# A change to a kernel

A Trainium2 kernel in raw Bass. Each change is traced through the code before it is run; then its result is given, and at the end why.

## The kernel

This version passes the check below.

~~~python
from contextlib import ExitStack
import concourse.bass as bass
from concourse import mybir
F32 = mybir.dt.float32
F32R = mybir.dt.float32r
I32 = mybir.dt.int32
ALU = mybir.AluOpType
ACT = mybir.ActivationFunctionType
P = 128
FIELDS, E = 40, 64
HALVES = 2
COUPLES = FIELDS // 2
STEPS = COUPLES
CHUNK = 512
QRING, STAGES, WRING, PRING = 6, 7, 4, 3
GATHER_LEAD = STAGES - 1
SUM_LAG = 2
W_LEAD = 3
TOWER_GATHERS = 4
POOL_SPLITS = 8
def pair_index(i, j):
    return i * (2 * FIELDS - 1 - i) // 2 + (j - i - 1)
def plan_units():
    units = []
    for J in range(STEPS - 1):
        units += [(J, [(m, 2 * J + 1), (m, 2 * J + 2)]) for m in range(J + 1)]
    last = STEPS - 1
    units += [(last, [(m + 1, FIELDS - 1), (m, FIELDS - 1)]) for m in range(COUPLES - 2, -1, -2)]
    return units
def tower_kernel(nc, dense_ctx, ids, tables, W_top1, b_top1, W_top2, b_top2, W_top3, param, out):
    B, CTX = dense_ctx.shape
    H1, H2 = W_top1.shape[1], W_top2.shape[1]
    PAIRS = param.shape[1]
    HB = B // HALVES
    BLOCKS = HB // P
    CHUNKS = HB // CHUNK
    M1, M2 = H1 // P, H2 // P
    UNITS = plan_units()
    NU = len(UNITS)
    NT = 2 * NU
    UPG = 32
    GROUPS = -(-NU // UPG)
    first_of_step = {}
    units_of_step = {}
    for u, (J, _) in enumerate(UNITS):
        first_of_step.setdefault(J, u)
        units_of_step[J] = units_of_step.get(J, 0) + 1
    last_tile_of_q = {}
    for u, (_, tiles) in enumerate(UNITS):
        for t, (m, j) in enumerate(tiles):
            last_tile_of_q[j] = 2 * u + t
    def is_single(m, j):
        return 2 * m + 1 == j
    FIRST_COUPLES = [range(2), range(5)]
    turn_in = [{}, {}]
    for J in range(STEPS - 2):
        n = units_of_step[J]
        turn_in[0][first_of_step[J] + n - (1 if J < 6 else 2 if J < 8 else 5)] = J + 2
    for J in range(2, STEPS - 3):
        turn_in[1][first_of_step[J]] = J + 3
    q_hi_in, q_lo_in = [{}, {}], [{}, {}]
    for h in range(HALVES):
        turn_slot = {F: u for u, F in turn_in[h].items()}
        at = lo = -1
        for k in range(1, FIELDS):
            step = (k - 1) // 2
            first = first_of_step[step]
            if k // 2 not in FIRST_COUPLES[h] or k > QRING:
                at = max(at, turn_slot.get(k // 2, 0), first - (7 if k % 2 else 4),
                         first_of_step[step - 2] if step > 2 else 0)
                assert at < first
            q_hi_in[h].setdefault(at, []).append(k)
            for piece in range(CHUNKS):
                lo = max(lo, min(at + 1 + piece, first - 1) if at >= 0 else -1)
                q_lo_in[h].setdefault(lo, []).append((k, piece))
    def q_order(h, k):
        return h * (FIELDS - 1) + max(k - 1, 0)
    DVE_SPLITS = [u < first_of_step[POOL_SPLITS] for u in range(NU)] + [u < W_LEAD for u in range(NU)]
    ctx = ExitStack()
    with ctx:
        def sb(name, shape, dt=F32):
            return ctx.enter_context(nc.sbuf_tensor(name, shape, dt))
        def psum(name, shape):
            return ctx.enter_context(nc.psum_tensor(name, shape, F32))
        def sem(name):
            return ctx.enter_context(nc.semaphore(name))
        idx = sb("idx", [P, B // P, FIELDS], I32)
        stage = sb("stage", [P, STAGES, BLOCKS, 2, E])
        pT = sb("pT", [P, COUPLES, HB])
        q = sb("q", [P, QRING, HB], F32R)
        w_raw = sb("w_raw", [P, WRING, 4 * E])
        w_split = sb("w_split", [P, WRING, 2, 4 * E], F32R)
        prod = sb("prod", [P, PRING, 2, HB])
        zs = sb("zs", [P, GROUPS, HB])
        sel = sb("sel", [P, 62])
        sel_single = sb("sel_single", [P, 62])
        ident = sb("ident", [P, P])
        ctx_rows = sb("ctx_rows", [P, B // P, 32])
        zeros = sb("zeros", [32, H1])
        b1 = sb("b1", [P, M1])
        b2 = sb("b2", [P, M2])
        w3 = sb("w3", [P, M2])
        MLP_COUPLE = 8
        y_sb = pT[0:1, 8, :]
        h2 = pT[:, 9:11, :]
        h1 = pT[:, 11:15, :]
        w2 = pT[:, 15, 0:M1 * H2].rearrange("p (k n) -> p k n", n=H2)
        w1 = pT[:, 16:20, :].rearrange("p a b -> p (a b)")[:, 0:GROUPS * H1].rearrange(
            "p (g n) -> p g n", n=H1)
        w1_rows = nc.dram_tensor("w1_rows", [GROUPS * P, H1], F32, kind="Internal").ap()
        T = [psum(f"T{i}", [P, HB]) for i in range(2)]
        turn = psum("turn", [P, HB])
        z = psum("z", [P, CHUNKS, CHUNK])
        ids_in = sem("ids_in")
        consts_in = sem("consts_in")
        consts_made = sem("consts_made")
        zeroed = sem("zeroed")
        ident_made = sem("ident_made")
        gathered = [sem(f"gathered{i}") for i in range(STAGES)]
        turned = sem("turned")
        p_ready = sem("p_ready")
        q_hi_ready = sem("q_hi_ready")
        q_lo_ready = sem("q_lo_ready")
        w_in = [sem(f"w_in{i}") for i in range(WRING)]
        w_hi_ready = sem("w_hi_ready")
        w_lo_dve = sem("w_lo_dve")
        w_lo_pool = sem("w_lo_pool")
        T_ready = sem("T_ready")
        prod_ready = sem("prod_ready")
        summed = sem("summed")
        z_out = sem("z_out")
        w1_placed = sem("w1_placed")
        tower_in = sem("tower_in")
        layer_done = sem("layer_done")
        layer_out = sem("layer_out")
        y_out = sem("y_out")
        block = ctx.enter_context(nc.Block())
        TOWER_BLOCKS = CHUNKS * (M1 + M2 + 1)
        W1_DMAS = (STEPS - 1) * STEPS // 2 + COUPLES + 1 + 4
        def wait_w_lo(eng, U):
            n = sum(DVE_SPLITS[:U + 1])
            if DVE_SPLITS[U]:
                eng.wait_ge(w_lo_dve, n)
            else:
                eng.wait_ge(w_lo_pool, U + 1 - n)
        w_counts = {}
        total = [0] * WRING
        for U in range(HALVES * NU):
            total[U % WRING] += 32 if UNITS[U % NU][0] < STEPS - 1 else 64
            w_counts[U] = total[U % WRING]
        def tower_bank(n):
            return T[n // 2 % 2][:, CHUNK * (n % 2):CHUNK * (n % 2 + 1)]
        def as_loaded(ap, J):
            return ap if J == STEPS - 1 else ap.rearrange("p (i j e) -> p i j e", j=2, i=2)
        def as_split(ap, J):
            return ap if J == STEPS - 1 else ap.rearrange("p (j i e) -> p i j e", j=2, i=2)
        @block.sync
        def _(sp):
            sp.dma_start(idx[:, :, :], ids.rearrange("(c p) f -> p c f", p=P)).then_inc(ids_in, 16)
            def load_weights(U):
                J, tiles = UNITS[U % NU]
                s = U % WRING
                if U >= WRING:
                    wait_w_lo(sp, U - WRING)
                for half in (0, E):
                    dst = w_raw[half:half + E, s, :]
                    if J < STEPS - 1:
                        m = tiles[0][0]
                        at, step = pair_index(2 * m, 2 * J + 1), FIELDS - 2 - 2 * m
                        src = bass.AP(param.tensor, at * E,
                                      [[PAIRS * E, E], [step * E, 2], [1, 2 * E]])
                        sp.dma_start(dst.rearrange("p (i x) -> p i x", i=2), src).then_inc(w_in[s], 16)
                    else:
                        for t, (m, j) in enumerate(tiles):
                            at, step = pair_index(2 * m, j), FIELDS - 2 - 2 * m
                            src = bass.AP(param.tensor, at * E,
                                          [[PAIRS * E, E], [step * E, 2], [1, E]])
                            sp.dma_start(dst[:, 2 * E * t:2 * E * (t + 1)].rearrange(
                                "p (i e) -> p i e", i=2), src).then_inc(w_in[s], 16)
            def place_w1(u):
                J, tiles = UNITS[u]
                g, v = divmod(u, UPG)
                s, par = divmod(v, 2)
                row = g * P + 64 * par + 2 * s
                if J < STEPS - 1:
                    m = tiles[0][0]
                    step = FIELDS - 2 - 2 * m
                    src = bass.AP(W_top1.tensor, pair_index(2 * m, 2 * J + 1) * H1,
                                  [[H1, 2], [step * H1, 2], [1, H1]])
                    dst = bass.AP(w1_rows.tensor, row * H1, [[32 * H1, 2], [H1, 2], [1, H1]])
                    sp.dma_start(dst, src).then_inc(w1_placed, 16)
                else:
                    for t, (m, j) in enumerate(tiles):
                        step = FIELDS - 2 - 2 * m
                        src = bass.AP(W_top1.tensor, pair_index(2 * m, j) * H1, [[step * H1, 2], [1, H1]])
                        sp.dma_start(w1_rows[row + 32 * t:row + 32 * t + 2, :], src).then_inc(w1_placed, 16)
            def load_tower(h):
                if h == 0:
                    sp.wait_ge(w1_placed, 16 * W1_DMAS)
                sp.wait_ge(prod_ready, h * NT + NT - 20 + 6)
                sp.dma_start(w1, w1_rows.rearrange("(g p) n -> p g n", p=P)).then_inc(tower_in, 16)
                sp.dma_start(w2, W_top2.rearrange("(k p) n -> p k n", p=P)).then_inc(tower_in, 16)
            for U in range(HALVES * NU):
                load_weights(U)
                if U < NU:
                    place_w1(U)
                if U == WRING:
                    base = (GROUPS - 1) * P
                    used = NU % UPG
                    sp.dma_start(w1_rows[base + used:base + used + CTX, :],
                                 W_top1[PAIRS:PAIRS + CTX, :]).then_inc(w1_placed, 16)
                    sp.wait_ge(zeroed, 1)
                    for quad in range(4):
                        a = base + 32 * quad + used + (CTX if quad == 0 else 0)
                        n = base + 32 * (quad + 1) - a
                        sp.dma_start(w1_rows[a:a + n, :], zeros[0:n, :]).then_inc(w1_placed, 16)
                if U == NU + W_LEAD - 1:
                    load_tower(0)
            load_tower(1)
        @block.gpsimd
        def _(pool):
            pool.wait_ge(ids_in, 16)
            def gather(a, n):
                h, F = divmod(a, COUPLES)
                c, x = divmod(n, 2)
                if a >= STAGES and n == 0:
                    pool.wait_ge(turned, a - STAGES + 1)
                pool.indirect_dma_start(
                    out=stage[:, a % STAGES, c, x, :], out_offset=None, in_=tables[2 * F + x][:, :],
                    in_offset=bass.IndirectOffsetOnAxis(ap=idx[:, h * BLOCKS + c, 2 * F + x:2 * F + x + 1], axis=0),
                ).then_inc(gathered[a % STAGES], 16)
            def split_lo(U):
                J = UNITS[U % NU][0]
                s = U % WRING
                pool.wait_ge(w_hi_ready, U + 1)
                pool.tensor_tensor(as_split(w_split[:, s, 1, :], J), as_loaded(w_raw[:, s, :], J),
                                   as_split(w_split[:, s, 0, :], J).bitcast(F32), ALU.subtract).then_inc(w_lo_pool, 1)
            for n in range(2 * BLOCKS):
                gather(0, n)
            pool.wait_ge(ident_made, 1)
            pool.affine_select(out=ident[:, :], in_=ident[:, :], compare_op=ALU.not_equal, fill=1.0,
                               base=0, pattern=[[-1, P]], channel_multiplier=1).then_inc(ident_made, 1)
            for a in range(1, GATHER_LEAD):
                for n in range(2 * BLOCKS):
                    gather(a, n)
            n_of_couple, done = 2 * BLOCKS, 0
            BEHIND = (POOL_SPLITS + 3 - GATHER_LEAD) * n_of_couple
            todo = [(a, n) for a in range(GATHER_LEAD, HALVES * COUPLES) for n in range(2 * BLOCKS)]
            for U in range(HALVES * NU):
                h, u = divmod(U, NU)
                J = UNITS[u][0]
                n, k = units_of_step[J], u - first_of_step[J]
                if U + W_LEAD < HALVES * NU and not DVE_SPLITS[U + W_LEAD]:
                    split_lo(U + W_LEAD)
                if h == 0:
                    upto = min(J * n_of_couple + n_of_couple * (k + 1) // n,
                               BEHIND + max(0, 7 * (u - first_of_step[POOL_SPLITS]) // 4))
                else:
                    upto = (STEPS + TOWER_GATHERS) * n_of_couple + 3 * (u + 1) // 2
                while done < min(upto, len(todo)):
                    gather(*todo[done])
                    done += 1
                if U == NU - 1:
                    while done < (STEPS + TOWER_GATHERS) * n_of_couple:
                        gather(*todo[done])
                        done += 1
        @block.scalar
        def _(act):
            with nc.allow_non_contiguous_dma(reason="biases and the last layer, 1024 values"):
                act.dma_start(b1[:, :], b_top1.rearrange("(m p) -> p m", p=P)).then_inc(consts_in, 16)
                act.dma_start(b2[:, :], b_top2.rearrange("(m p) -> p m", p=P)).then_inc(consts_in, 16)
                act.dma_start(w3[:, :], W_top3.rearrange("(m p) o -> p (m o)", p=P)).then_inc(consts_in, 16)
            act.wait_ge(zeroed, 4)
            used = NU % UPG
            act.dma_start(ctx_rows[:, :, used:used + CTX],
                          dense_ctx.rearrange("(c p) x -> p c x", p=P)).then_inc(consts_in, 16)
            def split_hi(U):
                J = UNITS[U % NU][0]
                s = U % WRING
                act.wait_ge(w_in[s], w_counts[U])
                if U >= WRING:
                    act.wait_ge(T_ready, 2 * (U - WRING) + 2)
                act.copy(as_split(w_split[:, s, 0, :], J), as_loaded(w_raw[:, s, :], J)).then_inc(w_hi_ready, 1)
            def take_couple(h, F):
                act.wait_ge(turned, h * COUPLES + F + 1)
                if h and F == 0:
                    act.wait_ge(prod_ready, h * NT)
                if h and F == MLP_COUPLE:
                    act.wait_ge(y_out, 16 * h)
                act.copy(pT[:, F, :], turn[:, :]).then_inc(p_ready, 1)
            def take_q_hi(h, k):
                Q, side = q_order(h, k), E * (k % 2)
                act.wait_ge(p_ready, h * COUPLES + k // 2 + 1)
                if Q >= QRING:
                    hh, kk = divmod(Q - QRING, FIELDS - 1)
                    act.wait_ge(T_ready, hh * NT + last_tile_of_q[kk + 1] + 1)
                act.copy(q[side:side + E, Q % QRING, :], pT[side:side + E, k // 2, :]).then_inc(q_hi_ready, 1)
            def take_first(h, F):
                take_couple(h, F)
                for k in q_hi_in[h][-1]:
                    if k // 2 == F:
                        take_q_hi(h, k)
            def take_z(h, g):
                G = h * GROUPS + g
                act.wait_ge(summed, h * NU + min(UPG * (g + 1), NU))
                if h:
                    act.wait_ge(layer_done, TOWER_BLOCKS * h)
                act.copy(zs[:, g, 0:CHUNK], z[:, 0, :]).then_inc(z_out, 1)
                act.copy(zs[0:64, g, CHUNK:HB], z[64:P, 1, :]).then_inc(z_out, 1)
                act.copy(zs[64:P, g, CHUNK:HB], z[0:64, 1, :]).then_inc(z_out, 1)
            def tower(h):
                n = TOWER_BLOCKS * h
                def step(f):
                    nonlocal n
                    act.wait_ge(layer_done, n + 1)
                    f(tower_bank(n)).then_inc(layer_out, 1)
                    n += 1
                if h == 0:
                    act.wait_ge(consts_in, 64)
                for c in range(CHUNKS):
                    cols = slice(CHUNK * c, CHUNK * (c + 1))
                    for m in range(M1):
                        step(lambda t: act.activation(h1[:, m, cols], t, ACT.Relu, bias=b1[:, m:m + 1]))
                        F = c * M1 + m + 1
                        if h + 1 < HALVES and F in FIRST_COUPLES[h + 1]:
                            take_first(h + 1, F)
                for c in range(CHUNKS):
                    cols = slice(CHUNK * c, CHUNK * (c + 1))
                    for m in range(M2):
                        step(lambda t: act.activation(h2[:, m, cols], t, ACT.Relu, bias=b2[:, m:m + 1]))
                for c in range(CHUNKS):
                    cols = slice(CHUNK * c, CHUNK * (c + 1))
                    step(lambda t: act.copy(y_sb[:, cols], t[0:1, :]))
                act.wait_ge(layer_out, TOWER_BLOCKS * (h + 1))
                act.dma_start(out[h * HB:(h + 1) * HB, :].rearrange("b o -> o b"), y_sb).then_inc(y_out, 16)
            for U in range(W_LEAD):
                split_hi(U)
            for F in FIRST_COUPLES[0]:
                take_first(0, F)
            for h in range(HALVES):
                for u in range(NU):
                    if h * NU + u + W_LEAD < HALVES * NU:
                        split_hi(h * NU + u + W_LEAD)
                    if u - SUM_LAG + 1 > 0 and (u - SUM_LAG + 1) % UPG == 0:
                        take_z(h, (u - SUM_LAG + 1) // UPG - 1)
                    if u in turn_in[h]:
                        take_couple(h, turn_in[h][u])
                    for k in q_hi_in[h].get(u, []):
                        take_q_hi(h, k)
                if h + 1 < HALVES:
                    take_first(h + 1, 0)
                take_z(h, GROUPS - 1)
                tower(h)
            act.wait_ge(y_out, 16 * HALVES)
        @block.vector
        def _(dve):
            def split_lo(U):
                J = UNITS[U % NU][0]
                s = U % WRING
                dve.wait_ge(w_hi_ready, U + 1)
                dve.tensor_tensor(as_split(w_split[:, s, 1, :], J), as_loaded(w_raw[:, s, :], J),
                                  as_split(w_split[:, s, 0, :], J).bitcast(F32), ALU.subtract).then_inc(w_lo_dve, 1)
            def q_lo(h, k, piece):
                Q, side, other = q_order(h, k), E * (k % 2), E * (1 - k % 2)
                cols = slice(CHUNK * piece, CHUNK * (piece + 1))
                dve.wait_ge(q_hi_ready, Q + 1)
                dve.tensor_tensor(q[other:other + E, Q % QRING, cols], pT[side:side + E, k // 2, cols],
                                  q[side:side + E, Q % QRING, cols].bitcast(F32),
                                  ALU.subtract).then_inc(q_lo_ready, 1)
            def products(h, u, t):
                U = h * NU + u
                m, j = UNITS[u][1][t]
                tile = 2 * U + t
                dve.wait_ge(T_ready, tile + 1)
                dve.wait_ge(p_ready, h * COUPLES + m + 1)
                if U >= PRING:
                    dve.wait_ge(summed, U - PRING + 1)
                dve.tensor_tensor(prod[:, U % PRING, t, :], T[t][:, :], pT[:, m, :],
                                  ALU.mult).then_inc(prod_ready, 1)
            dve.memset(ident[:, :], 0.0).then_inc(ident_made, 1)
            dve.memset(zeros[:, :], 0.0).then_inc(zeroed, 1)
            dve.memset(ctx_rows[:, :, :], 0.0).then_inc(zeroed, 1)
            dve.memset(sel[:, :], 0.0).then_inc(zeroed, 1)
            dve.memset(sel_single[:, :], 0.0).then_inc(zeroed, 1)
            dve.wait_ge(zeroed, 4)
            dve.memset(sel[0:E, 30:31], 1.0).then_inc(consts_made, 1)
            dve.memset(sel[E:P, 31:32], 1.0).then_inc(consts_made, 1)
            dve.memset(sel_single[0:E, 30:31], 1.0).then_inc(consts_made, 1)
            for U in range(W_LEAD):
                split_lo(U)
            for h in range(HALVES):
                for k, piece in q_lo_in[h][-1]:
                    q_lo(h, k, piece)
                for u in range(NU):
                    products(h, u, 0)
                    U = h * NU + u + W_LEAD
                    if U < HALVES * NU and DVE_SPLITS[U]:
                        split_lo(U)
                    pieces = q_lo_in[h].get(u, [])
                    for k, piece in pieces:
                        if k not in q_hi_in[h].get(u, []):
                            q_lo(h, k, piece)
                    products(h, u, 1)
                    for k, piece in pieces:
                        if k in q_hi_in[h].get(u, []):
                            q_lo(h, k, piece)
        @block.tensor
        def _(pe):
            def turn_couple(h, F):
                a = h * COUPLES + F
                if a:
                    pe.wait_ge(p_ready, a)
                pe.wait_ge(gathered[a % STAGES], 16 * 2 * BLOCKS * (a // STAGES + 1))
                for c in range(BLOCKS):
                    mm = pe.transpose(turn[:, P * c:P * (c + 1)],
                                      stage[:, a % STAGES, c, :, :].rearrange("p x e -> p (x e)"), ident[:, :])
                mm.then_inc(turned, 1)
            def bilinear(h, u, t):
                U = h * NU + u
                tile = 2 * U + t
                Q = q_order(h, UNITS[u][1][t][1])
                wait_w_lo(pe, U)
                pe.wait_ge(q_lo_ready, CHUNKS * (Q + 1))
                if h and u == 0:
                    pe.wait_ge(layer_out, TOWER_BLOCKS * h)
                if tile >= 2:
                    pe.wait_ge(prod_ready, tile - 1)
                for c in range(CHUNKS):
                    for part in (0, 1):
                        mm = pe.matmul(T[t][:, CHUNK * c:CHUNK * (c + 1)],
                                       w_split[:, U % WRING, part, P * t:P * (t + 1)],
                                       q[:, Q % QRING, CHUNK * c:CHUNK * (c + 1)],
                                       start=(part == 0), stop=(part == 1))
                mm.then_inc(T_ready, 1)
            def reduce(h, u):
                U = h * NU + u
                g, v = divmod(u, UPG)
                s, par = divmod(v, 2)
                in_group = min(UPG, NU - g * UPG)
                pe.wait_ge(prod_ready, 2 * U + 2)
                if v == 0 and (h or g):
                    pe.wait_ge(z_out, 3 * (h * GROUPS + g))
                for c in range(CHUNKS):
                    for t, (m, j) in enumerate(UNITS[u][1]):
                        quad = 2 * (par if c == 0 else 1 - par) + t
                        pick = sel_single if is_single(m, j) else sel
                        mm = pe.matmul(z[32 * quad:32 * quad + 32, c, :], pick[:, 30 - 2 * s:62 - 2 * s],
                                       prod[:, U % PRING, t, CHUNK * c:CHUNK * (c + 1)],
                                       start=(v < 2), stop=(v + 2 >= in_group))
                mm.then_inc(summed, 1)
            def add_ctx(h):
                if h == 0:
                    pe.wait_ge(consts_in, 64)
                for c in range(BLOCKS):
                    chunk, at = divmod(P * c, CHUNK)
                    quad = 0 if chunk == 0 else 2
                    pe.matmul(z[32 * quad:32 * quad + 32, chunk, at:at + P],
                              ctx_rows[:, h * BLOCKS + c, :], ident[:, :], start=False, stop=False)
            def tower(h):
                n = TOWER_BLOCKS * h
                pe.wait_ge(tower_in, 32 * (h + 1))
                pe.wait_ge(prod_ready, NT * (h + 1))
                def block_of(M, parts):
                    nonlocal n
                    if n >= TOWER_BLOCKS * h + 4:
                        pe.wait_ge(layer_out, n - 3)
                    for i, (w, x) in enumerate(parts):
                        if n == TOWER_BLOCKS * h:
                            pe.wait_ge(z_out, 3 * (GROUPS * h + i + 1))
                        mm = pe.matmul(tower_bank(n)[0:M, :], w, x,
                                       start=(i == 0), stop=(i == len(parts) - 1))
                    mm.then_inc(layer_done, 1)
                    n += 1
                for c in range(CHUNKS):
                    cols = slice(CHUNK * c, CHUNK * (c + 1))
                    for m in range(M1):
                        F = c * M1 + m
                        if F and h + 1 < HALVES and F in FIRST_COUPLES[h + 1]:
                            turn_couple(h + 1, F)
                        block_of(P, [(w1[:, g, P * m:P * (m + 1)], zs[:, g, cols]) for g in range(GROUPS)])
                for c in range(CHUNKS):
                    cols = slice(CHUNK * c, CHUNK * (c + 1))
                    pe.wait_ge(layer_out, TOWER_BLOCKS * h + (c + 1) * M1)
                    for m in range(M2):
                        block_of(P, [(w2[:, k, P * m:P * (m + 1)], h1[:, k, cols]) for k in range(M1)])
                for c in range(CHUNKS):
                    cols = slice(CHUNK * c, CHUNK * (c + 1))
                    pe.wait_ge(layer_out, TOWER_BLOCKS * h + CHUNKS * M1 + (c + 1) * M2)
                    block_of(1, [(w3[:, k:k + 1], h2[:, k, cols]) for k in range(M2)])
            pe.wait_ge(ident_made, 2)
            pe.wait_ge(consts_made, 3)
            for h in range(HALVES):
                if h == 0:
                    for F in FIRST_COUPLES[h]:
                        turn_couple(h, F)
                for u in range(NU + SUM_LAG):
                    if u < NU:
                        bilinear(h, u, 0)
                    if u == NU + SUM_LAG - 1 and h + 1 < HALVES:
                        turn_couple(h + 1, 0)
                    if u >= SUM_LAG:
                        reduce(h, u - SUM_LAG)
                    if u - SUM_LAG == (GROUPS - 1) * UPG + 1:
                        add_ctx(h)
                    if u in turn_in[h]:
                        turn_couple(h, turn_in[h][u])
                    if u < NU:
                        bilinear(h, u, 1)
                tower(h)
def kernel(**inputs):
    import numpy as np
    from concourse import bacc
    from concourse.bass_utils import run_bass_kernel_spmd
    names = (["dense_ctx", "ids"] + [f"tbl_{f}" for f in range(FIELDS)]
             + ["W_top1", "b_top1", "W_top2", "b_top2", "W_top3", "L0_rec_param"])
    nc = bacc.Bacc("TRN2", target_bir_lowering=False, num_devices=1)
    arrays, aps = {}, {}
    for name in names:
        a = np.ascontiguousarray(inputs[name])
        arrays[f"in_{name}"] = a
        aps[name] = nc.dram_tensor(f"in_{name}", a.shape, mybir.dt.from_np(a.dtype), kind="ExternalInput").ap()
    B = inputs["dense_ctx"].shape[0]
    out = nc.dram_tensor("out_y", (B, 1), F32, kind="ExternalOutput").ap()
    tower_kernel(nc, aps["dense_ctx"], aps["ids"], [aps[f"tbl_{f}"] for f in range(FIELDS)],
                 aps["W_top1"], aps["b_top1"], aps["W_top2"], aps["b_top2"], aps["W_top3"],
                 aps["L0_rec_param"], out)
    r = run_bass_kernel_spmd(nc, [arrays], core_ids=[0])
    return r.results[0]["out_y"]
~~~

## The check

Each version is built for the chip and then run in the instruction-level simulator with its race detector on. The run must end, and the outputs must be finite and agree with the reference within bounds. A version can fail by a data race, a semaphore race, a deadlock, NaN or inf, wrong values, a read of memory that it has not written, or a refusal by the build. The simulator fills memory that was never written with NaN and refuses most reads of bytes that still belong to an earlier tile.

## Change 1, to the kernel above

~~~diff
--- before.py
+++ after.py
@@ -18,6 +18,8 @@
 W_LEAD = 3
 TOWER_GATHERS = 4
 POOL_SPLITS = 8
+LOOKUP_FIELDS = range(2, 11)
+LOOKUP_ROWS = 1280
 def pair_index(i, j):
     return i * (2 * FIELDS - 1 - i) // 2 + (j - i - 1)
 def plan_units():
@@ -73,6 +75,16 @@
             for piece in range(CHUNKS):
                 lo = max(lo, min(at + 1 + piece, first - 1) if at >= 0 else -1)
                 q_lo_in[h].setdefault(lo, []).append((k, piece))
+    LOOKUPS = [f for f in LOOKUP_FIELDS if tables[f].shape[0] <= LOOKUP_ROWS]
+    SLICES = {f: -(-tables[f].shape[0] // P) for f in LOOKUPS}
+    SLICE_ROWS = 125
+    assert all(SLICES[f] * SLICE_ROWS == tables[f].shape[0] for f in LOOKUPS) and len(LOOKUPS) <= 4
+    slices_before = {f: sum(SLICES[x] for x in LOOKUPS[:n]) for n, f in enumerate(LOOKUPS)}
+    ONEHOTS = 4
+    PART = 11 * E
+    assert all((SLICES[f] + 1) * E <= PART for f in LOOKUPS)
+    def gathered_fields(h, F):
+        return [x for x in (0, 1) if h or 2 * F + x not in LOOKUPS]
     def q_order(h, k):
         return h * (FIELDS - 1) + max(k - 1, 0)
     DVE_SPLITS = [u < first_of_step[POOL_SPLITS] for u in range(NU)] + [u < W_LEAD for u in range(NU)]
@@ -91,6 +103,8 @@
         w_raw = sb("w_raw", [P, WRING, 4 * E])
         w_split = sb("w_split", [P, WRING, 2, 4 * E], F32R)
         prod = sb("prod", [P, PRING, 2, HB])
+        with nc.sbuf_tensor("lookup_parts", [P, 4 * PART + ONEHOTS * HB], F32R) as lookup_parts:
+            pass
         zs = sb("zs", [P, GROUPS, HB])
         sel = sb("sel", [P, 62])
         sel_single = sb("sel_single", [P, 62])
@@ -107,6 +121,21 @@
         w2 = pT[:, 15, 0:M1 * H2].rearrange("p (k n) -> p k n", n=H2)
         w1 = pT[:, 16:20, :].rearrange("p a b -> p (a b)")[:, 0:GROUPS * H1].rearrange(
             "p (g n) -> p g n", n=H1)
+        def looked_table(n):
+            return pT[0:SLICE_ROWS, 8 + n, :]
+        def looked_ids(n):
+            return pT[:, 12 + n, :]
+        def looked_part(n, part):
+            at = PART * (2 * (n % 2) + part)
+            return lookup_parts[0:SLICE_ROWS, at:at + PART]
+        def onehot(i):
+            at = PART * 4 + HB * (i % ONEHOTS)
+            return lookup_parts[0:SLICE_ROWS, at:at + HB]
+        diag = pT[:, 19, :]
+        ids_f = sb("ids_f", [P, max(1, len(LOOKUPS)), BLOCKS])
+        ones = sb("ones", [P, P])
+        row_int = sb("row_int", [P, 16], I32)
+        row_of = sb("row_of", [P, 16])
         w1_rows = nc.dram_tensor("w1_rows", [GROUPS * P, H1], F32, kind="Internal").ap()
         T = [psum(f"T{i}", [P, HB]) for i in range(2)]
         turn = psum("turn", [P, HB])
@@ -134,6 +163,18 @@
         layer_done = sem("layer_done")
         layer_out = sem("layer_out")
         y_out = sem("y_out")
+        tables_in = sem("tables_in")
+        tables_padded = sem("tables_padded")
+        ids_cast = sem("ids_cast")
+        rows_numbered = sem("rows_numbered")
+        diag_made = sem("diag_made")
+        ids_spread = sem("ids_spread")
+        ids_row = sem("ids_row")
+        table_hi = sem("table_hi")
+        table_lo = sem("table_lo")
+        onehot_made = sem("onehot_made")
+        onehot_used = sem("onehot_used")
+        looked_out = sem("looked_out")
         block = ctx.enter_context(nc.Block())
         TOWER_BLOCKS = CHUNKS * (M1 + M2 + 1)
         W1_DMAS = (STEPS - 1) * STEPS // 2 + COUPLES + 1 + 4
@@ -148,6 +189,10 @@
         for U in range(HALVES * NU):
             total[U % WRING] += 32 if UNITS[U % NU][0] < STEPS - 1 else 64
             w_counts[U] = total[U % WRING]
+        gathers_of, total = {}, [0] * STAGES
+        for a in range(HALVES * COUPLES):
+            total[a % STAGES] += BLOCKS * len(gathered_fields(*divmod(a, COUPLES)))
+            gathers_of[a] = 16 * total[a % STAGES]
         def tower_bank(n):
             return T[n // 2 % 2][:, CHUNK * (n % 2):CHUNK * (n % 2 + 1)]
         def as_loaded(ap, J):
@@ -157,6 +202,9 @@
         @block.sync
         def _(sp):
             sp.dma_start(idx[:, :, :], ids.rearrange("(c p) f -> p c f", p=P)).then_inc(ids_in, 16)
+            for n, f in enumerate(LOOKUPS):
+                sp.dma_start(looked_table(n)[:, 0:E * SLICES[f]].rearrange("p (t e) -> p t e", e=E),
+                             tables[f].rearrange("(t p) e -> p t e", p=SLICE_ROWS)).then_inc(tables_in, 16)
             def load_weights(U):
                 J, tiles = UNITS[U % NU]
                 s = U % WRING
@@ -219,10 +267,17 @@
             load_tower(1)
         @block.gpsimd
         def _(pool):
+            pool.iota(row_int[:, :], pattern=[[SLICE_ROWS, 16]], base=0, channel_multiplier=1
+                      ).then_inc(rows_numbered, 1)
+            pool.wait_ge(ident_made, 1)
+            pool.affine_select(out=ident[:, :], in_=ident[:, :], compare_op=ALU.not_equal, fill=1.0,
+                               base=0, pattern=[[-1, P]], channel_multiplier=1).then_inc(ident_made, 1)
             pool.wait_ge(ids_in, 16)
             def gather(a, n):
                 h, F = divmod(a, COUPLES)
                 c, x = divmod(n, 2)
+                if x not in gathered_fields(h, F):
+                    return
                 if a >= STAGES and n == 0:
                     pool.wait_ge(turned, a - STAGES + 1)
                 pool.indirect_dma_start(
@@ -235,12 +290,7 @@
                 pool.wait_ge(w_hi_ready, U + 1)
                 pool.tensor_tensor(as_split(w_split[:, s, 1, :], J), as_loaded(w_raw[:, s, :], J),
                                    as_split(w_split[:, s, 0, :], J).bitcast(F32), ALU.subtract).then_inc(w_lo_pool, 1)
-            for n in range(2 * BLOCKS):
-                gather(0, n)
-            pool.wait_ge(ident_made, 1)
-            pool.affine_select(out=ident[:, :], in_=ident[:, :], compare_op=ALU.not_equal, fill=1.0,
-                               base=0, pattern=[[-1, P]], channel_multiplier=1).then_inc(ident_made, 1)
-            for a in range(1, GATHER_LEAD):
+            for a in range(GATHER_LEAD):
                 for n in range(2 * BLOCKS):
                     gather(a, n)
             n_of_couple, done = 2 * BLOCKS, 0
@@ -287,7 +337,9 @@
                     act.wait_ge(prod_ready, h * NT)
                 if h and F == MLP_COUPLE:
                     act.wait_ge(y_out, 16 * h)
-                act.copy(pT[:, F, :], turn[:, :]).then_inc(p_ready, 1)
+                x = gathered_fields(h, F)
+                part = slice(E * x[0], E * (x[-1] + 1))
+                act.copy(pT[part, F, :], turn[0:E * len(x), :]).then_inc(p_ready, 1)
             def take_q_hi(h, k):
                 Q, side = q_order(h, k), E * (k % 2)
                 act.wait_ge(p_ready, h * COUPLES + k // 2 + 1)
@@ -333,10 +385,34 @@
                     step(lambda t: act.copy(y_sb[:, cols], t[0:1, :]))
                 act.wait_ge(layer_out, TOWER_BLOCKS * (h + 1))
                 act.dma_start(out[h * HB:(h + 1) * HB, :].rearrange("b o -> o b"), y_sb).then_inc(y_out, 16)
-            for U in range(W_LEAD):
-                split_hi(U)
-            for F in FIRST_COUPLES[0]:
-                take_first(0, F)
+            def spread_ids(n):
+                act.wait_ge(ids_spread, n + 1)
+                act.copy(looked_ids(n), T[n % 2][:, :]).then_inc(ids_row, 1)
+            def split_table(n, f):
+                cols = slice(0, E * (SLICES[f] + 1))
+                act.wait_ge(tables_in, 16 * len(LOOKUPS))
+                act.wait_ge(tables_padded, n + 1)
+                if n >= 2:
+                    act.wait_ge(onehot_used, slices_before[LOOKUPS[n - 1]])
+                act.copy(looked_part(n, 0)[:, cols], looked_table(n)[:, cols]).then_inc(table_hi, 1)
+            def take_looked(f):
+                part = slice(E * (f % 2), E * (f % 2 + 1))
+                act.wait_ge(onehot_used, slices_before[f] + SLICES[f])
+                act.copy(pT[part, f // 2, :], z[0:E, :, :].rearrange("p c n -> p (c n)")).then_inc(looked_out, 1)
+            for n, f in enumerate(LOOKUPS[:2]):
+                split_table(n, f)
+                spread_ids(n)
+            for n, f in enumerate(LOOKUPS):
+                if n + 2 < len(LOOKUPS):
+                    split_table(n + 2, LOOKUPS[n + 2])
+                    spread_ids(n + 2)
+                take_looked(f)
+                if n == 1:
+                    take_first(0, 0)
+                if n == 2:
+                    for U in range(W_LEAD):
+                        split_hi(U)
+                    take_first(0, 1)
             for h in range(HALVES):
                 for u in range(NU):
                     if h * NU + u + W_LEAD < HALVES * NU:
@@ -377,7 +453,31 @@
                     dve.wait_ge(summed, U - PRING + 1)
                 dve.tensor_tensor(prod[:, U % PRING, t, :], T[t][:, :], pT[:, m, :],
                                   ALU.mult).then_inc(prod_ready, 1)
+            def make_diag(n):
+                dve.wait_ge(ids_cast, len(LOOKUPS))
+                dve.wait_ge(ident_made, 2)
+                if n:
+                    dve.wait_ge(ids_spread, n)
+                for c in range(BLOCKS):
+                    dve.tensor_scalar(diag[:, P * c:P * (c + 1)], ident[:, :], ids_f[:, n, c:c + 1],
+                                      None, ALU.mult).then_inc(diag_made, 1)
+            def split_table(n, f):
+                cols = slice(0, E * (SLICES[f] + 1))
+                dve.wait_ge(table_hi, n + 1)
+                dve.tensor_tensor(looked_part(n, 1)[:, cols], looked_table(n)[:, cols],
+                                  looked_part(n, 0)[:, cols].bitcast(F32), ALU.subtract).then_inc(table_lo, 1)
+            def make_onehots(n, f):
+                dve.wait_ge(ids_row, n + 1)
+                for t in range(SLICES[f]):
+                    i = slices_before[f] + t
+                    if i >= ONEHOTS:
+                        dve.wait_ge(onehot_used, i - ONEHOTS + 1)
+                    dve.tensor_scalar(onehot(i), looked_ids(n)[0:SLICE_ROWS, :], row_of[0:SLICE_ROWS, t:t + 1],
+                                      None, ALU.is_equal).then_inc(onehot_made, 1)
             dve.memset(ident[:, :], 0.0).then_inc(ident_made, 1)
+            for n, f in enumerate(LOOKUPS):
+                dve.memset(looked_table(n)[:, E * SLICES[f]:E * (SLICES[f] + 1)], 0.0).then_inc(tables_padded, 1)
+            dve.memset(ones[:, :], 1.0).then_inc(consts_made, 1)
             dve.memset(zeros[:, :], 0.0).then_inc(zeroed, 1)
             dve.memset(ctx_rows[:, :, :], 0.0).then_inc(zeroed, 1)
             dve.memset(sel[:, :], 0.0).then_inc(zeroed, 1)
@@ -386,8 +486,22 @@
             dve.memset(sel[0:E, 30:31], 1.0).then_inc(consts_made, 1)
             dve.memset(sel[E:P, 31:32], 1.0).then_inc(consts_made, 1)
             dve.memset(sel_single[0:E, 30:31], 1.0).then_inc(consts_made, 1)
-            for U in range(W_LEAD):
-                split_lo(U)
+            dve.wait_ge(rows_numbered, 1)
+            dve.tensor_copy(row_of[:, :], row_int[:, :]).then_inc(rows_numbered, 1)
+            dve.wait_ge(ids_in, 16)
+            for n, f in enumerate(LOOKUPS):
+                dve.tensor_copy(ids_f[:, n, :], idx[:, 0:BLOCKS, f]).then_inc(ids_cast, 1)
+            for n in range(2):
+                make_diag(n)
+            dve.wait_ge(rows_numbered, 2)
+            for n, f in enumerate(LOOKUPS):
+                split_table(n, f)
+                if n + 2 < len(LOOKUPS):
+                    make_diag(n + 2)
+                make_onehots(n, f)
+                if n == 2:
+                    for U in range(W_LEAD):
+                        split_lo(U)
             for h in range(HALVES):
                 for k, piece in q_lo_in[h][-1]:
                     q_lo(h, k, piece)
@@ -410,10 +524,12 @@
                 a = h * COUPLES + F
                 if a:
                     pe.wait_ge(p_ready, a)
-                pe.wait_ge(gathered[a % STAGES], 16 * 2 * BLOCKS * (a // STAGES + 1))
+                pe.wait_ge(gathered[a % STAGES], gathers_of[a])
+                x = gathered_fields(h, F)
+                x = slice(x[0], x[-1] + 1)
                 for c in range(BLOCKS):
-                    mm = pe.transpose(turn[:, P * c:P * (c + 1)],
-                                      stage[:, a % STAGES, c, :, :].rearrange("p x e -> p (x e)"), ident[:, :])
+                    mm = pe.transpose(turn[0:E * (x.stop - x.start), P * c:P * (c + 1)],
+                                      stage[:, a % STAGES, c, x, :].rearrange("p x e -> p (x e)"), ident[:, :])
                 mm.then_inc(turned, 1)
             def bilinear(h, u, t):
                 U = h * NU + u
@@ -488,11 +604,41 @@
                     pe.wait_ge(layer_out, TOWER_BLOCKS * h + CHUNKS * M1 + (c + 1) * M2)
                     block_of(1, [(w3[:, k:k + 1], h2[:, k, cols]) for k in range(M2)])
             pe.wait_ge(ident_made, 2)
-            pe.wait_ge(consts_made, 3)
+            pe.wait_ge(consts_made, 4)
+            def spread_ids(n):
+                if n >= 2:
+                    pe.wait_ge(ids_row, n - 1)
+                for c in range(CHUNKS):
+                    pe.wait_ge(diag_made, BLOCKS * n + BLOCKS // CHUNKS * (c + 1))
+                    mm = pe.matmul(T[n % 2][:, CHUNK * c:CHUNK * (c + 1)], ones[:, :],
+                                   diag[:, CHUNK * c:CHUNK * (c + 1)], start=True, stop=True)
+                mm.then_inc(ids_spread, 1)
+            def look_up(n, f):
+                if n:
+                    pe.wait_ge(looked_out, n)
+                pe.wait_ge(table_lo, n + 1)
+                for t in range(SLICES[f]):
+                    i = slices_before[f] + t
+                    pe.wait_ge(onehot_made, i + 1)
+                    for part, table in enumerate((looked_part(n, 0), looked_part(n, 1))):
+                        for c in range(CHUNKS):
+                            mm = pe.matmul(z[:, c, :], table[:, E * t:E * (t + 2)],
+                                           onehot(i)[:, CHUNK * c:CHUNK * (c + 1)],
+                                           start=(t + part == 0), stop=(t + 1 == SLICES[f] and part == 1))
+                    mm.then_inc(onehot_used, 1)
+            for n in range(2):
+                spread_ids(n)
+            for n, f in enumerate(LOOKUPS):
+                if n + 2 < len(LOOKUPS):
+                    spread_ids(n + 2)
+                look_up(n, f)
+                if n == 1:
+                    turn_couple(0, 0)
+                if n == 2:
+                    turn_couple(0, 1)
+            pe.wait_ge(ids_row, len(LOOKUPS))
+            pe.wait_ge(looked_out, len(LOOKUPS))
             for h in range(HALVES):
-                if h == 0:
-                    for F in FIRST_COUPLES[h]:
-                        turn_couple(h, F)
                 for u in range(NU + SUM_LAG):
                     if u < NU:
                         bilinear(h, u, 0)
~~~

### Trace

**1. Hunks in order.**
- Constants `LOOKUP_FIELDS`, `LOOKUP_ROWS`.
- `LOOKUPS`, `SLICES`, `slices_before`, `gathered_fields`: index planning.
- `lookup_parts`: SBUF, its context closed at once, just before `zs`.
- Views of pT couples 8 to 15 and 19; new `ids_f`, `ones`, `row_int`, `row_of`; twelve semaphores.
- `gathers_of` replaces a constant gather count.
- SP: table loads into pT.
- Pool: iota; the ident fill moves ahead of the gathers; some gathers are skipped.
- ACT: `take_couple` handles halves; new `spread_ids`, `split_table`, `take_looked`; prologue reordered.
- DVE: diag, table low parts, onehots.
- PE: partial transposes; `spread_ids` into T, `look_up` into z; first couples moved.

**2. Sizes and aliasing.** T, turn and z each hold HB fp32; PSUM of 16 KiB fits HB = 1024, so BLOCKS = 8, CHUNKS = 2. NU = 190 + 10 = 200, GROUPS = 7. `lookup_parts` is 4·704 + 4·1024 = 6912 words, 27648 bytes. `zs` is 7·4096 = 28672 bytes. Does the freed region spill into `sel` or `ident`? With stack reuse it starts where `zs` starts and ends 1024 bytes before it does, so only `zs` overlaps it.

Bytes with H1 = 512: idx 2560, stage 28672, pT 81920, q 24576, w_raw 4096, w_split 8192, prod 24576, zs 28672, selectors 496, ident 512, ctx_rows 2048, zeros 2048, biases about 40: 208408. New tensors add 128 + 512 + 64 + 64 = 768, giving 209176. The Trainium skill's SBUF page gives about 208 KiB usable, 212992 bytes. It fits.

**3. When is `zs` first written?** `take_z(0,0)` waits `summed` ≥ 32. PE reaches reduce only after every `look_up` matmul, and those matmuls waited on `onehot_made` and `table_lo`. All accesses to `lookup_parts` therefore precede the write.

**4. Which fields qualify?** `setup_inputs` is not printed, so row counts and the length of `LOOKUPS` are unseen. The assertions need rows equal to 125 per slice and at most four fields; 1000 rows gives 8 slices, 1250 gives 10. `PART` is 11 blocks, so 10 slices plus a pad fit. Fewer than three fields would leave out `turn_couple(0, 1)`, and two fields in one couple would empty `x[0]`. The code is plainly shaped for four fields in separate couples; the trace assumes that.

**5. Skipped gathers.** `if x not in gathered_fields(h, F): return` precedes the `turned` wait made at n == 0. Can an even looked-up field skip a needed wait? The wait needs a ≥ 7; lookups have h = 0 and F ≤ 5. No slot wait is lost. For a = 2 with one field, `gathers_of` is 16·8 = 128; for a = 9 on the same slot it is 128 + 256 = 384, matching the increments. PE transposes only the gathered x slice, into `turn[0:64]`, and ACT reads exactly that, so no unwritten stage bytes are read.

**6. ident and iota.** DVE memset raises `ident_made` to 1, Pool fills and raises it to 2; DVE diag and PE both wait 2. Iota raises `rows_numbered` to 1; DVE waits 1, casts, raises to 2, waits 2 before the onehots. Increments are ordered. `row_int[p,t] = p + 125t` matches the load `(t p) e -> p t e`. `ones` is covered by `consts_made` 4.

**7. Spreading ids.** diag column j holds id j on one partition; ones.T @ diag puts the id on every partition, one nonzero term per sum. Overwriting diag for n waits `ids_spread` ≥ n, so PE finished n−1. T[0] is rewritten at n = 2 after `ids_row` ≥ 1, meaning ACT has read it. The main loop starts after `ids_row` 4, so bilinear cannot collide with the ACT copy.

**8. Table parts.** Pad columns are memset by DVE and table columns come by DMA, disjoint. ACT waits `tables_in` 64, the total of all four, and `tables_padded` n+1. DVE waits `table_hi`, which carries both. At n = 2, slot 0 is reused: ACT waits `onehot_used` ≥ S0, and DVE inherits this through `table_hi` 3. At n = 3 the wait is S0 + S1. Both are exact.

**9. Lookup matmuls.** Slice t uses columns 64t to 64t+128; the last t reaches 64(S+1), which is written through the pad. Rows 0 to 63 of z hold the lookup; the other rows are ignored. Each bank gets `start` once, at t = part = 0. Onehot slot i is rewritten after `onehot_used` ≥ i − 3. z is rewritten after `looked_out` ≥ n, and the first reduce follows `looked_out` 4. Reduce then starts each bank and quadrant with v < 2, clearing leftover bits. Operands are F32R on both sides, written as F32R by ACT and DVE. High plus low against a 0/1 row returns the table value as closely as the weight split does.

**10. Does the prologue cycle?** With four fields:
- PE spreads 0 and 1 after DVE diags 0 and 1; diag 1 needs `ids_spread` 1.
- DVE splits table 0, diag 2 (`ids_spread` 2), onehots 0 (`ids_row` 1).
- PE spread 2, then `look_up(0)`. ACT meanwhile waits for S0, splits 2, takes 0.
- PE spread 3, `look_up(1)` after `looked_out` 1, then `turn_couple(0,0)`. ACT splits 3 after S0 + S1, takes 1, takes couple 0.
- PE `look_up(2)` after `looked_out` 2; DVE already made those onehots, then waits for `w_hi_ready`, which ACT gives after `take_looked(2)`.
- PE `turn_couple(0,1)` needs `p_ready` 1, given. ACT takes couple 1. DVE and PE finish lookup 3.

Nothing waits backwards. SP's load 4 waits for `split_lo(0)`, which arrives late but needs no further SP load.

**11. ACT reading its own lookup.** `take_q_hi` waits `p_ready`, not `looked_out`. Is a looked-up half ordered before the read? Couple 1's field can only be n = 0 (field 2 or 3, one allowed). `turn_couple(0,1)` follows `looked_out` ≥ 2, and ACT waits `turned` 2. Later couples are turned after PE's `looked_out` 4. DVE products get the same order through `T_ready`.

**12. Borrowed pT couples.** Couples 8 to 15 and 19 are overwritten by `take_couple(0, F)` after a `turned` that follows all lookups, so table, id and diag readers are done. Lookup results land in couples 1 to 5, outside the borrowed set.

**13. Operand legality.** Copies shifting 0–63 to 64–127 mirror a legal start. All paired DVE inputs of the new code start at partition 0, so the Vector page's quadrant hang condition does not apply. Pool touches no PSUM. The Trainium skill does not say anything against a 125-row contraction.

**14. Weighing.** No fault was found. The riskiest new access is the onehot and table storage under `zs`, closed by `act.wait_ge(summed, ...)` in `take_z`. Residual doubt rests on the unseen table sizes and on the allocator's treatment of the closed tensor. The forecast is a pass.

Verdict before the run: it passes the check (chance of passing: 83 in 100).

### Result

The version passed the check.

## Why change 1 passed

A near version was refused by the build:

~~~text
AssertionError: memset: ap has dtype dt.float32r, which MEMSET cannot write (the compiler back end fails NEFF generation with NCC_IXCG864, an ISA check); memset a float32 bitcast of the access pattern instead, ap.bitcast(dt.float32), which fills it with the constant's float32 bits (a float32r matmul truncates the low 12 mantissa bits of whatever the tile holds)
  line 669, in kernel: tower_kernel(nc, aps["dense_ctx"], aps["ids"], [aps[f"tbl_{f}"] for f in range(FIELDS)],
  line 431, in tower_kernel: @block.vector
  line 478, in _: dve.memset(lookup_parts[0:SLICE_ROWS, 0:4 * PART], 0.0).then_inc(parts_zeroed, 1)
~~~

From that version to this one:

~~~diff
--- before.py
+++ after.py
@@ -165,5 +165,5 @@
         y_out = sem("y_out")
         tables_in = sem("tables_in")
-        parts_zeroed = sem("parts_zeroed")
+        tables_padded = sem("tables_padded")
         ids_cast = sem("ids_cast")
         rows_numbered = sem("rows_numbered")
@@ -390,7 +390,7 @@
                 act.copy(looked_ids(n), T[n % 2][:, :]).then_inc(ids_row, 1)
             def split_table(n, f):
-                cols = slice(0, E * SLICES[f])
-                act.wait_ge(tables_in, 16 * (n + 1))
-                act.wait_ge(parts_zeroed, 1)
+                cols = slice(0, E * (SLICES[f] + 1))
+                act.wait_ge(tables_in, 16 * len(LOOKUPS))
+                act.wait_ge(tables_padded, n + 1)
                 if n >= 2:
                     act.wait_ge(onehot_used, slices_before[LOOKUPS[n - 1]])
@@ -463,5 +463,5 @@
                                       None, ALU.mult).then_inc(diag_made, 1)
             def split_table(n, f):
-                cols = slice(0, E * SLICES[f])
+                cols = slice(0, E * (SLICES[f] + 1))
                 dve.wait_ge(table_hi, n + 1)
                 dve.tensor_tensor(looked_part(n, 1)[:, cols], looked_table(n)[:, cols],
@@ -476,5 +476,6 @@
                                       None, ALU.is_equal).then_inc(onehot_made, 1)
             dve.memset(ident[:, :], 0.0).then_inc(ident_made, 1)
-            dve.memset(lookup_parts[0:SLICE_ROWS, 0:4 * PART], 0.0).then_inc(parts_zeroed, 1)
+            for n, f in enumerate(LOOKUPS):
+                dve.memset(looked_table(n)[:, E * SLICES[f]:E * (SLICES[f] + 1)], 0.0).then_inc(tables_padded, 1)
             dve.memset(ones[:, :], 1.0).then_inc(consts_made, 1)
             dve.memset(zeros[:, :], 0.0).then_inc(zeroed, 1)
~~~

It most easily breaks at the last slice of each table. `look_up` loads `table[:, E * t:E * (t + 2)]`, so for t = S − 1 the stationary operand runs to column 64(S + 1), one 64-column block past the table. Those bytes in `lookup_parts` need a legal writer.

Here `dve.memset(looked_table(n)[:, E * SLICES[f]:E * (SLICES[f] + 1)], 0.0)` clears the block in `pT`, which is plain F32. ACT waits `tables_padded` ≥ n + 1 and copies `slice(0, E * (SLICES[f] + 1))` into the high part. DVE then subtracts over the same columns into the low part. Both F32R parts are thus filled by a copy and a subtraction.

The near version cleared `lookup_parts[0:SLICE_ROWS, 0:4 * PART]` directly, and that tensor is F32R. The message gives the rule: MEMSET cannot write float32r. Its splits covered only `E * SLICES[f]` columns, so the pad depended on that refused memset.

The other risk, lookup storage that appears to reuse the bytes of `zs`, is closed by ACT's `summed` wait in `take_z`: `reduce` is issued on PE only after every lookup.

On a chip. No chip run of this version is shown, and a pass in the simulator leaves that open.

The trace in hindsight. The forecast was right. Step 9 decided it, with step 8: the last slice's operand ends at 64(S + 1), and both splits write that far. Step 13 never tested the dtype of the new memset, the rule that refused the near version.

Step 10 is false in "DVE already made those onehots": `ONEHOTS` is 4 and slot i waits `onehot_used` ≥ i − 3, so DVE runs at most four slices ahead of PE. With the 8 or 10 slices that step 4 supposes, it finishes them during `look_up(2)`. The absence of a cycle still holds.

Step 4 rested on unseen table sizes, and step 2 on an unseen allocator. The pass settles that this build fits and runs in the simulator; it does not print the field count.

To carry over. When a change pads a float32r matmul operand, check that every column the last slice reads is written, and that no memset targets the float32r tensor itself except through a float32 bitcast; zeroing an F32 source and copying it across is legal here.
